# A change to a kernel

A Trainium2 kernel in raw Bass. Each change is traced through the code before it is run; then its result is given, and at the end why.

## The inputs

From the reference program:

~~~python
kernel_name = 'mk_adj_ffn_d4_adj_r2_1f68c5'
~~~

The reference program's inputs, by name, type and shape:

~~~text
x: float32 [1354, 256]
adj: float32 [1354, 1354]
L0_gnn_W_stack: float32 [2, 256, 512]
L0_ffn_Wr0: float32 [256, 4]
L0_ffn_W1_0: float32 [4, 256, 1024]
L0_ffn_b1_0: float32 [4, 1024]
L0_ffn_W2_0: float32 [4, 1024, 256]
L0_ffn_b2_0: float32 [4, 256]
L0_ffn_Wr1: float32 [256, 8]
L0_ffn_W1_1: float32 [8, 256, 1024]
L0_ffn_b1_1: float32 [8, 1024]
L0_ffn_W2_1: float32 [8, 1024, 256]
L0_ffn_b2_1: float32 [8, 256]
L1_gnn_W: float32 [256, 256]
L1_gnn_U: float32 [256, 256]
L1_ffn_ln_scale: float32 [256]
L1_ffn_ln_bias: float32 [256]
L1_ffn_shared_in_w: float32 [1024, 256]
L1_ffn_shared_out_w: float32 [256, 512]
L1_ffn_shared_out_b: float32 [256]
L1_ffn_expert_in_w: float32 [1024, 256]
L1_ffn_expert_out_weight: float32 [8, 256, 512]
L1_ffn_expert_out_bias: float32 [8, 256]
L1_ffn_group_gate_w: float32 [2, 256]
L1_ffn_expert_gate_w: float32 [8, 256]
L1_ffn_group_bias: float32 [2]
L1_ffn_expert_bias: float32 [8]
L2_gnn_W: float32 [256]
L2_ffn_gate_Wk: float32 [256, 256]
L2_ffn_gate_bk: float32 [256]
L2_ffn_expert_queries: float32 [8, 256]
L2_ffn_Wqkv: float32 [8, 768, 256]
L2_ffn_bqkv: float32 [8, 768]
L2_ffn_Wo: float32 [8, 256, 256]
L2_ffn_bo: float32 [8, 256]
L2_ffn_g1: float32 [8, 256]
L2_ffn_be1: float32 [8, 256]
L2_ffn_W1: float32 [8, 1024, 256]
L2_ffn_bf1: float32 [8, 1024]
L2_ffn_W2: float32 [8, 256, 1024]
L2_ffn_bf2: float32 [8, 256]
L2_ffn_g2: float32 [8, 256]
L2_ffn_be2: float32 [8, 256]
L3_gnn_W: float32 [256, 256]
L3_ffn_Wg: float32 [256, 8]
L3_ffn_W1: float32 [8, 256, 256]
L3_ffn_b1: float32 [8, 256]
L3_ffn_W2: float32 [8, 256, 256]
L3_ffn_b2: float32 [8, 256]
L3_ffn_gamma: float32 [8, 256]
L3_ffn_beta: float32 [8, 256]
~~~

## The kernel

This version passes the check below. Parts that the changes do not touch are left out, as marked.

~~~python
from contextlib import ExitStack
import numpy as np
import concourse.bass as bass
from concourse import mybir
F32 = mybir.dt.float32
F32R = mybir.dt.float32r
BF16 = mybir.dt.bfloat16
ALU = mybir.AluOpType
ACT = mybir.ActivationFunctionType
AX_X = mybir.AxisListType.X
P = 128
N = 1354
D = 256
KD = D // P
NB = -(-N // P)
NP = NB * P
CH = 3
CW = -(-N // CH)
NT = CH * CW
TG = [(0, 4), (4, 4), (8, 3)]
KCH = [(0, 512), (512, 512), (1024, N - 1024)]
BANK = 512
LN_EPS = 1e-5
BIG = 1e30
FF = 1024
FT = FF // P
# ... lines 27 to 30 left out
    def sb(self, name, shape, dt=F32):
        return self.ctx.enter_context(self.nc.sbuf_tensor(f"{self.tag}_{name}", shape, dt))
# ... lines 33 to 73 left out
def stage_norm(nc, g, tag, src, dst, dst_t, gain=None, shift=None):
    with ExitStack() as ctx:
# ... lines 76 to 115 left out
        def _(act):
# ... lines 117 to 120 left out
            for b0, nb in TG:
                for k in range(KD):
                    act.wait_ge(turned_full, t + 1)
                    into = dst_t[:, k, b0 * P:(b0 + nb) * P]
                    if gain is None:
                        nc.scalar.activation(into, turned[t % 4][:, 0:nb * P], ACT.Copy).then_inc(turned_read, 1)
                    else:
                        nc.scalar.activation(into, turned[t % 4][:, 0:nb * P], ACT.Identity, scale=gain[:, k:k + 1],
                                             bias=shift[:, k:k + 1]).then_inc(turned_read, 1)
                    t += 1
def stage_project(nc, g, tag, src_t, w_dram, feature_major, token_major):
    cols = w_dram.shape[1]
    tiles = [(c0 + j * P, target, j) for c0, target in feature_major for j in range(KD)]
    with ExitStack() as ctx:
# ... lines 135 to 147 left out
        def _(pool):
            for _, target in feature_major:
                nc.gpsimd.memset(target[:, :, NT:NP], 0.0).then_inc(pads_zero, 1)
            pool.wait_ge(pads_zero, len(feature_major))
        @block.tensor
        def _(pe):
            pe.wait_ge(w_loaded, 16)
            for t, (c0, _, _) in enumerate(tiles):
                if t >= 2:
                    pe.wait_ge([wide_read_act, wide_read_dve][t % 2], t // 2)
                for c in range(CH):
                    for k in range(KD):
                        last = nc.tensor.matmul(wide[t % 2][:, c, 0:CW], w[:, k, c0:c0 + P],
                                                src_t[:, k, c * CW:(c + 1) * CW], start=(k == 0), stop=(k == KD - 1))
# ... lines 162 to 171 left out
        def drain(eng, copy, parity, wide_read, row_read):
            for t, (_, target, j) in enumerate(tiles):
                if t % 2 == parity:
                    eng.wait_ge(wide_full, t + 1)
                    copy(target[:, j, 0:NT].rearrange("p (c n) -> p c n", c=CH), wide[t % 2][:, :, 0:CW])\
# ... lines 177 to 187 left out
def stage_graph_attention(nc, g, tag, q_t, k_t, v, finish, masked_rows=None):
    with ExitStack() as ctx:
        s = Pool(nc, ctx, tag)
        e = [s.sb(f"e{i}", [P, NP]) for i in range(2)]
# ... lines 192 to 216 left out
        def _(pool):
            for i in range(2):
                nc.gpsimd.memset(e[i][:, N:NP], 0.0).then_inc(e_pad, 1)
# ... lines 220 to 240 left out
        def _(pe):
            def score(b, c):
                if c == 0 and b >= 2:
                    pe.wait_ge(max_done if masked_rows is not None else exp_done, b - 1)
                k0, w = KCH[c]
                for k in range(KD):
                    last = nc.tensor.matmul(scores[b % 2][:, k0:k0 + w], q_t[:, k, b * P:(b + 1) * P],
                                            k_t[:, k, k0:k0 + w], start=(k == 0), stop=(k == KD - 1))
# ... lines 249 to 286 left out
        def _(dve):
            link = chain(dve, v_step)
            def row_max(b):
                dve.wait_ge(scores_full, b + 1)
                if masked_rows is None:
                    nc.vector.tensor_reduce(neg_max[:, b:b + 1], scores[b % 2][:, 0:N], AX_X, ALU.max, negate=True)\
                        .then_inc(max_done, 1)
                    return
                dve.wait_ge(bias_done, b + 1)
                if b >= 2:
                    dve.wait_ge(exp_done, b - 1)
                link(nc.vector.tensor_tensor(kept[b % 2][:], scores[b % 2][:, 0:N], rows[b % 2][:], ALU.add))
                nc.vector.tensor_reduce(neg_max[:, b:b + 1], kept[b % 2][:], AX_X, ALU.max, negate=True)\
                    .then_inc(max_done, 1)
            row_max(0)
            if masked_rows is not None:
                dve.wait_ge(self_added, NB)
            for b in range(NB):
                for c, (t0, n) in enumerate(TG):
# ... lines 306 to 311 left out
                if b + 1 < NB:
                    row_max(b + 1)
# ... lines 314 to 317 left out
def gat_layers(nc, g, w_stack):
    layers = w_stack.shape[0]
    for layer in range(layers):
        with ExitStack() as ctx:
            s = Pool(nc, ctx, f"gat{layer}")
            wh_t, ws_t, wh = s.sb("wh_t", [P, KD, NP]), s.sb("ws_t", [P, KD, NP]), s.sb("wh", [P, NB, D])
# ... lines 324 to 337 left out
def masked_attention(nc, g, w, u, adj):
    with ExitStack() as ctx:
        s = Pool(nc, ctx, "nbr")
        h_t, hu_t, h = s.sb("h_t", [P, KD, NP]), s.sb("hu_t", [P, KD, NP]), s.sb("h", [P, NB, D])
# ... lines 342 to 373 left out
def stage_route(nc, g, tag, src_t, gate, width, rule, weights, mask, bias=None, keys=None):
    with ExitStack() as ctx:
# ... lines 376 to 385 left out
        if keys is not None:
            wk = s.sb("wk", [P, KD, D])
            bk = s.sb("bk", [P, KD])
            keys_t = s.sb("keys_t", [P, KD, NP])
# ... lines 390 to 402 left out
        if keys is not None:
            @block.gpsimd
            def _(pool):
                nc.gpsimd.memset(keys_t[:, :, NT:NP], 0.0).then_inc(pads, 1)
        @block.tensor
        def _(pe):
            pe.wait_ge(w_loaded, 16 * loads)
            seen = src_t
            if keys is not None:
                for j in range(KD):
                    for c in range(CH):
                        for k in range(KD):
                            last = nc.tensor.matmul(wide[j][:, c, 0:CW], wk[:, k, j * P:(j + 1) * P],
                                                    src_t[:, k, c * CW:(c + 1) * CW], start=(k == 0), stop=(k == KD - 1))
# ... lines 417 to 426 left out
        def _(act):
            if keys is not None:
                act.wait_ge(w_loaded, 16 * loads)
                for j in range(KD):
                    act.wait_ge(keys_full, j + 1)
                    nc.scalar.activation(keys_t[:, j, 0:NT].rearrange("p (c n) -> p c n", c=CH), wide[j][:, :, 0:CW],
# ... lines 433 to 436 left out
        def _(dve):
# ... lines 438 to 440 left out
            if rule == "grouped":
# ... lines 442 to 444 left out
                first, second = c1, c2
                link(nc.vector.tensor_tensor(first, logits[:, :, 8], logits[:, :, 9], ALU.is_ge))
                link(nc.vector.tensor_scalar(second, first, -1.0, 1.0, ALU.mult, ALU.add))
                chosen, other, exps = work[0][:, :, 0:4], work[1][:, :, 0:4], work[3][:, :, 0:4]
                link(nc.vector.tensor_tensor(chosen, logits[:, :, 0:4], over(first, 4), ALU.mult))
# ... lines 450 to 457 left out
                for i, group in enumerate((first, second)):
# ... lines 459 to 475 left out
def stage_spread(nc, g, tag, coefficients, width, table_dram, acc, add, mask=None, mask_dram=None):
    with ExitStack() as ctx:
        s = Pool(nc, ctx, tag)
        table = s.sb("table", [width, D])
        turned_sb = s.sb("turned_sb", [width, NP])
        mask_sb = s.sb("mask_sb", [width, NP])
# ... lines 482 to 488 left out
        def _(sync):
            sync.dma_start(table[:], table_dram).then_inc(loaded, 16)
            if mask is not None:
                sync.wait_ge(turned_read, 2 * CH)
                sync.dma_start(mask_dram[0:width, :], mask_sb[:, 0:NT]).then_inc(stored, 16)
                sync.wait_ge(stored, 16)
        @block.tensor
        def _(pe):
            for src, into in ((coefficients, turned), (mask, mask_ps)):
                if src is None:
                    continue
                for c, (b0, n) in enumerate(TG):
                    for b in range(b0, b0 + n):
                        last = nc.tensor.transpose(into[:, c, (b - b0) * P:(b - b0 + 1) * P], src[:, b, :], g.ident[:])
# ... lines 503 to 511 left out
        def _(act):
            n_read = 0
            for src, into, sb in ((coefficients, turned, turned_sb), (mask, mask_ps, mask_sb)):
                if src is None:
                    continue
                for c, (b0, n) in enumerate(TG):
                    n_read += 1
                    act.wait_ge(turned_full, n_read)
                    nc.scalar.activation(sb[:, b0 * P:(b0 + n) * P], into[:, c, 0:n * P], ACT.Copy).then_inc(turned_read, 1)
# ... lines 521 to 528 left out
def stage_experts(nc, g, tag, src_t, w1_dram, b1_dram, w2_dram, weights, acc, mask_dram=None, norm=None):
    experts, _, hidden = w1_dram.shape
    ht = hidden // P
    with ExitStack() as ctx:
# ... lines 533 to 535 left out
        h = s.sb("h", [P, ht, NP])
# ... lines 537 to 541 left out
        if mask_dram is not None:
            mask = s.sb("mask", [P, NT])
            xm = s.sb("xm", [P, KD, NT])
# ... lines 545 to 585 left out
        def _(pool):
            nc.gpsimd.memset(h[:, :, NT:NP], 0.0).then_inc(h_pad, 1)
            if mask_dram is not None:
                def apply_mask():
                    for k in range(KD):
                        nc.gpsimd.tensor_tensor(xm[:, k, :], src_t[:, k, 0:NT], mask[:], ALU.mult).then_inc(masked, 1)
# ... lines 592 to 610 left out
        def _(pe):
            pe.wait_ge(h_pad, 1)
            with pe.Fori(0, experts) as e:
# ... lines 614 to 616 left out
                for f in range(ht):
                    pe.wait_ge(wide_read, ht * e + (f + 1))
                    for c in range(CH):
                        for k in range(KD):
                            last = nc.tensor.matmul(wide[f % 2][:, c, 0:CW], w1[:, k, f * P:(f + 1) * P],
                                                    x_in[:, k, c * CW:(c + 1) * CW], start=(k == 0), stop=(k == KD - 1))
# ... lines 623 to 625 left out
                for b in range(NB):
                    slot = row[b % 2]
                    pe.wait_ge(row_read, NB * e + max(b + 1, 2))
                    for f in range(ht):
                        last = nc.tensor.matmul(slot[:, 0:D], h[:, f, b * P:(b + 1) * P], w2[:, f, :],
# ... lines 631 to 633 left out
        def _(act):
            act.sem_inc(wide_read, 2)
            act.wait_ge(b1_loaded, 16)
            with act.Fori(0, experts) as e:
                for f in range(ht):
                    act.wait_ge(wide_full, ht * e + (f + 1))
                    nc.scalar.activation(h[:, f, 0:NT].rearrange("p (c n) -> p c n", c=CH), wide[f % 2][:, :, 0:CW],
# ... lines 641 to 686 left out
def two_level_experts(nc, g, a):
    with ExitStack() as ctx:
        s = Pool(nc, ctx, "lv")
        h0 = s.sb("h0", [P, NB, D])
        for level, experts in enumerate((a["L0_ffn_Wr0"].shape[1], a["L0_ffn_Wr1"].shape[1])):
# ... lines 692 to 711 left out
def stage_aggregate(nc, g, tag, values, width, finish):
    with ExitStack() as ctx:
        s = Pool(nc, ctx, tag)
        part = [s.sb(f"part{i}", [P, NB, width], BF16) for i in range(3)]
# ... lines 716 to 720 left out
        def _(dve):
            link = chain(dve, v_step)
            for b0, n in TG:
                v, r = values[:, b0:b0 + n, :], rest[:, b0:b0 + n, :]
                hi, mid, lo = (p[:, b0:b0 + n, :] for p in part)
                link(nc.vector.tensor_copy(hi, v))
                link(nc.vector.tensor_tensor(r, v, hi, ALU.subtract))
                link(nc.vector.tensor_copy(mid, r))
                nc.vector.tensor_tensor(lo, r, mid, ALU.subtract).then_inc(split, 1)
# ... lines 730 to 733 left out
        def _(pe):
            for b in range(NB):
                if b >= 4:
                    pe.wait_ge(out_read, b - 3)
                for t in range(NB):
# ... lines 739 to 741 left out
                    for i in range(3):
                        last = nc.tensor.matmul(out[b % 4][:, 0:width], g.adj_t[:, t, b * P:(b + 1) * P],
                                                part[i][:, t, :], start=(t == 0 and i == 0),
# ... lines 745 to 803 left out
def stage_hyperbolic_values(nc, g, prod, values):
    with ExitStack() as ctx:
        s = Pool(nc, ctx, "hypv")
        x_norm, m_norm, clipped, log_plus, log_minus, series, square, at, factor, gamma = (
            s.sb(n, [P, NB]) for n in ("x_norm", "m_norm", "clipped", "log_plus", "log_minus", "series", "square",
                                       "at", "factor", "gamma"))
# ... lines 810 to 813 left out
        def _(act):
# ... lines 815 to 829 left out
            hand(nc.scalar.activation(at[:], at[:], ACT.Tanh))
# ... lines 831 to 835 left out
        def _(dve):
# ... lines 837 to 846 left out
            artanh(link, nc, clipped[:], log_plus[:], log_minus[:], series[:], square[:], at[:])
            hand(nc.vector.tensor_tensor(at[:], at[:], factor[:], ALU.mult))
            take()
            link(nc.vector.reciprocal(factor[:], m_norm[:]))
            link(nc.vector.tensor_tensor(factor[:], factor[:], at[:], ALU.mult))
# ... lines 852 to 864 left out
def stage_hyperbolic_end(nc, g, gathered):
    with ExitStack() as ctx:
        s = Pool(nc, ctx, "hype")
        inv, sq, root, n, clipped, log_plus, log_minus, series, square, at, factor, scale = (
            s.sb(nm, [P, NB]) for nm in ("inv", "sq", "root", "n", "clipped", "log_plus", "log_minus", "series",
                                         "square", "at", "factor", "scale"))
# ... lines 871 to 876 left out
        def _(act):
# ... lines 878 to 894 left out
            hand(nc.scalar.activation(at[:], at[:], ACT.Tanh))
# ... lines 896 to 911 left out
            hand(nc.scalar.activation(at[:], root[:], ACT.Tanh))
        @block.vector
        def _(dve):
# ... lines 915 to 935 left out
            artanh(link, nc, clipped[:], log_plus[:], log_minus[:], series[:], square[:], at[:])
            hand(nc.vector.tensor_tensor(at[:], at[:], alpha, ALU.mult))
            take()
            link(nc.vector.reciprocal(n[:], n[:]))
            link(nc.vector.tensor_tensor(at[:], at[:], n[:], ALU.mult))
            link(nc.vector.tensor_tensor(factor[:], factor[:], at[:], ALU.mult))
            link(nc.vector.tensor_tensor(root[:], sq[:], at[:], ALU.mult))
            link(nc.vector.tensor_tensor(root[:], root[:], at[:], ALU.mult))
# ... lines 944 to 947 left out
            artanh(link, nc, clipped[:], log_plus[:], log_minus[:], series[:], square[:], at[:])
            link(nc.vector.reciprocal(root[:], root[:]))
            link(nc.vector.tensor_tensor(at[:], at[:], root[:], ALU.mult))
            link(nc.vector.tensor_tensor(scale[:], factor[:], at[:], ALU.mult))
# ... lines 952 to 957 left out
            link(nc.vector.tensor_tensor(at[:], at[:], root[:], ALU.mult))
            for b in range(NB):
                link(nc.vector.scalar_tensor_tensor(out=g.x[:, b, :], in0=r[:, b, :], scalar=at[:, b:b + 1],
# ... lines 961 to 963 left out
def stage_gated_hidden(nc, g, tag, src_t, w_drams, h):
    pairs = [(i, j) for i in range(len(w_drams)) for j in range(HT)]
    with ExitStack() as ctx:
        s = Pool(nc, ctx, tag)
        w = [s.sb(f"w{i}", [P, KD, 2 * HID]) for i in range(len(w_drams))]
        gate = [s.sb(f"gate{i}", [P, NT]) for i in range(2)]
# ... lines 970 to 975 left out
        def _(sync):
            for i, dram in enumerate(w_drams):
                sync.dma_start(w[i][:], dram.rearrange("(k p) o -> p k o", p=P)).then_inc(w_loaded[i], 16)
        @block.gpsimd
        def _(pool):
            nc.gpsimd.memset(h[:, :, NT:NP], 0.0).then_inc(pad, 1)
            pool.wait_ge(pad, 1)
        @block.tensor
        def _(pe):
            for t, (i, j) in enumerate(pairs):
                if j == 0:
                    pe.wait_ge(w_loaded[i], 16)
                for half, (full, read) in enumerate(((a_full, gate_done), (b_full, h_done))):
                    if t:
                        pe.wait_ge(read, t)
                    for c in range(CH):
                        for k in range(KD):
                            last = nc.tensor.matmul(wide[half][:, c, 0:CW],
                                                    w[i][:, k, half * HID + j * P:half * HID + (j + 1) * P],
                                                    src_t[:, k, c * CW:(c + 1) * CW], start=(k == 0), stop=(k == KD - 1))
                    last.then_inc(full, 1)
        @block.scalar
        def _(act):
            for t in range(len(pairs)):
# ... lines 1000 to 1002 left out
                nc.scalar.activation(gate[t % 2][:].rearrange("p (c n) -> p c n", c=CH), wide[0][:, :, 0:CW], ACT.Silu)\
                    .then_inc(gate_done, 1)
        @block.vector
        def _(dve):
            for t in range(len(pairs)):
                dve.wait_ge(b_full, t + 1)
                dve.wait_ge(gate_done, t + 1)
                nc.vector.tensor_tensor(h[:, t, 0:NT].rearrange("p (c n) -> p c n", c=CH), wide[1][:, :, 0:CW],
# ... lines 1011 to 1062 left out
def shared_and_routed(nc, g, a):
    experts = a["L1_ffn_expert_gate_w"].shape[0]
    with ExitStack() as ctx:
# ... lines 1066 to 1085 left out
        h = s.sb("h", [P, 2 * HT, NP])
        stage_gated_hidden(nc, g, "srh", g.xn_t, [a["L1_ffn_shared_in_w"], a["L1_ffn_expert_in_w"]], h)
        stage_routed_out(nc, g, "sro", h, a["L1_ffn_shared_out_w"], a["L1_ffn_expert_out_weight"], weights, experts)
HEADS = 8
HD = D // HEADS
PAIRS = HEADS // 2
QR = 3 * HD
STEPS = CH * NB
UNITS = 2 * STEPS
RING = 3
# ... lines 1096 to 1102 stand in the diff
F_UNITS = 2 * FT
V_LINKS = CH * PAIRS + 2 * NB + 1 + 2 * NB + 2
def shares(items, slots):
    items = list(items)
    return [[m for n, m in enumerate(items) if n * slots // len(items) == i] for i in range(slots)]
FRONT_F2 = shares(range(0, 24), 6) + shares(range(46, MAX_CHUNKS), 5)
FRONT_F1 = shares(range(24, 46), F_UNITS)
def slab(nc, s, name, width):
    at = -(-nc.sbuf_base // 32) * 32
    s.sb(name, [P, width])
    assert nc.sbuf_base == at + 4 * width, (nc.sbuf_base, at, width)
    return at
def stage_transformer_experts(nc, g, a, weights, acc):
    experts = a["L2_ffn_Wqkv"].shape[0]
    with ExitStack() as ctx:
        s = Pool(nc, ctx, "tx")
        wqkv, wo = s.sb("wqkv", [P, KD, 3 * D]), s.sb("wo", [P, KD, D])
        w1, w2 = s.sb("w1", [P, KD, FF]), s.sb("w2", [P, FT, D])
        bv = s.sb("bv", [P, D])
# ... lines 1122 to 1134 stand in the diff
        x1_t = nc.alloc_sbuf_tensor_at("tx_x1t", [P, KD, NP], F32, offset=at2)
        p = s.sb("p", [P, PRING, CW])
        x1 = s.sb("x1", [P, NB, D])
        inv_sum = s.sb("inv_sum", [2 * HD, 2, CW])
        chunk_max = s.sb("chunk_max", [P, MAX_TILES, CH])
        neg_max = s.sb("neg_max", [P, MAX_TILES])
        m_hi, m_lo = s.sb("m_hi", [MAX_TILES, P], F32R), s.sb("m_lo", [MAX_TILES, P], F32R)
        ones = s.sb("ones", [P, HD])
        key_bias = s.sb("key_bias", [P, 1])
# ... lines 1144 to 1147 left out
        bank = s.ps("bank", [P, 8, BANK])
        wide = [bank[:, 0:3, :], bank[:, 3:6, :]]
        row = [bank[:, 6, :], bank[:, 7, :]]
        front_loaded, w_loaded, cols_loaded = s.sem("front_loaded"), s.sem("w_loaded"), s.sem("cols_loaded")
        ops_loaded = [s.sem("ops_loaded_even"), s.sem("ops_loaded_odd")]
        max_loaded, const_made = s.sem("max_loaded"), s.sem("const_made")
        qk_full, v_full, max_full, turned_max, s_full, pv_done = (
            s.sem(n) for n in ("qk_full", "v_full", "max_full", "turned_max", "s_full", "pv_done"))
# ... lines 1156 to 1166 left out
            body(0, False, True)
            with eng.Fori(1, experts - 1) as e:
                body(e, True, True)
            body(experts - 1, True, False)
        block = ctx.enter_context(nc.Block())
        nc.disable_value_cache = True
        @block.sync
        def _(sync):
            def load_front(e):
# ... lines 1176 to 1188 stand in the diff
                load_pair(1)
# ... lines 1190 to 1200 stand in the diff
                    sync.wait_ge(qk_full, 4 * e + 4)
                    load_front(e + 1)
                if before:
                    sync.wait_ge(f2_full, NB * e)
                sync.dma_start(wo[:], a["L2_ffn_Wo"][e].rearrange("(k p) o -> p k o", p=P)).then_inc(w_loaded, 16)
                sync.dma_start(w1[:], a["L2_ffn_W1"][e].rearrange("(k p) o -> p k o", p=P)).then_inc(w_loaded, 16)
                sync.dma_start(w2[:], a["L2_ffn_W2"][e].rearrange("(f p) o -> p f o", p=P)).then_inc(w_loaded, 16)
                if before:
                    sync.wait_ge(rows_used, e)
# ... lines 1210 to 1212 left out
                for pair in (2, 3):
                    sync.wait_ge(pv_done, PAIRS * STEPS * e + (pair - 1) * STEPS)
                    load_pair(pair)
                    load_max(e, pair)
                if after:
                    load_first_pairs(e + 1)
            load_front(0)
            sync.dma_start(cols[:], a["L2_ffn_cols"]).then_inc(cols_loaded, 16)
            sync.wait_ge(const_made, 4)
            load_first_pairs(0)
            over_experts(sync, body)
        @block.gpsimd
# ... lines 1225 to 1231 stand in the diff
            nc.gpsimd.memset(key_bias[:], 0.0).then_inc(key_zero, 1)
            pool.wait_ge(key_zero, 1)
            nc.gpsimd.affine_select(out=key_bias[:], in_=key_bias[:], compare_op=ALU.is_gt, fill=-BIG,
                                    base=N - (NB - 1) * P, pattern=[[0, 1]], channel_multiplier=-1)\
                .then_inc(const_made, 1)
            pool.sem_inc(z_used, 2)
            def add_result(e):
                for b in range(NB):
                    z_b = z[b % 2]
# ... lines 1241 to 1246 left out
            def body(e, before, after):
                pool.wait_ge(qk_full, 4 * e + 3)
                pool.sem_inc(pool_seen, 1)
                nc.gpsimd.memset(ctx_t[:, :, NT:NP], 0.0).then_inc(pads_zero, 1)
                if before:
# ... lines 1252 to 1261 left out
        def _(pe):
            def project(e, tile):
                c0 = (tile % 2) * D + (tile // 2) * P
                for c in range(CH):
                    for k in range(KD):
                        last = nc.tensor.matmul(wide[tile % 2][:, c, 0:CW], wqkv[:, k, c0:c0 + P],
                                                g.xn_t[:, k, c * CW:(c + 1) * CW], start=(k == 0), stop=(k == KD - 1))
                last.then_inc(qk_full, 1)
            def project_v(e, b):
                if b >= 2:
                    pe.wait_ge(v_read, NB * e + (b - 1))
                for k in range(KD):
                    last = nc.tensor.matmul(row[b % 2][:, 0:D], g.xn_t[:, k, b * P:(b + 1) * P],
                                            wqkv[:, k, 2 * D:3 * D], start=(k == 0), stop=(k == KD - 1))
                last.then_inc(v_full, 1)
            def max_scores(e, pair, m):
# ... lines 1278 to 1284 stand in the diff
                        pe.wait_ge(lo_done, 4 * e + 4)
                    else:
                        pe.wait_ge(m_lo_done, PAIRS * e + pair)
# ... lines 1288 to 1302 stand in the diff
                    u = UNITS * pair + 2 * step + i
# ... lines 1304 to 1311 stand in the diff
                chunk = CH * pair + c
                u = UNITS * pair + 2 * step
                if t == 0 and chunk >= 2:
                    pe.wait_ge(ctx_done, CH * PAIRS * e + (chunk - 1))
                if t == 0 and chunk == 0:
                    pe.wait_ge(v_read, NB * e + NB)
                    if before:
                        pe.wait_ge(f2_added, NB * e)
                pe.wait_ge(exp_done, PAIRS * UNITS * e + (u + 2))
                for i in range(2):
                    head = 2 * pair + i
                    for j, lhs in enumerate((v[:, t, head * HD:(head + 1) * HD], ones[:])):
                        lane = HD * (i + 2 * j)
                        last = nc.tensor.matmul(row[chunk % 2][lane:lane + HD, 0:CW], lhs, p[:, (u + i) % PRING, :],
# ... lines 1326 to 1333 stand in the diff
                    for step in range(STEPS):
                        if step + 1 < STEPS:
                            scores(e, pair, step + 1)
                        elif pair + 1 < PAIRS:
                            scores(e, pair + 1, 0)
                        chunks = MAX_AT.get(step, []) if pair + 1 < PAIRS else []
                        for m in chunks[:1]:
                            max_scores(e, pair + 1, m)
                        mix(e, pair, step, before)
                        for m in chunks[1:]:
# ... lines 1344 to 1349 stand in the diff
                for b in range(NB):
                    if b >= 2:
                        pe.wait_ge(wo_read, NB * e + (b - 1))
                    for k in range(KD):
                        last = nc.tensor.matmul(row[b % 2][:, 0:D], ctx_t[:, k, b * P:(b + 1) * P], wo[:, k, :],
# ... lines 1355 to 1362 stand in the diff
                for b0, nb in TG:
                    for k in range(KD):
                        if n >= 2:
                            pe.wait_ge(x1t_done, 6 * e + (n - 1))
                        for b in range(b0, b0 + nb):
                            if k == 0:
                                pe.wait_ge(y_done, NB * e + (b + 1))
                            last = nc.tensor.transpose(row[n % 2][:, (b - b0) * P:(b - b0 + 1) * P],
                                                       x1[:, b, k * P:(k + 1) * P], g.ident[:])
# ... lines 1372 to 1374 left out
                if after:
# ... lines 1376 to 1378 left out
                for i, (b0, nb) in enumerate(HALVES):
                    w = nb * P // 2
                    for n in range(F_UNITS):
                        t, c = n // 2, n % 2
                        if f >= RING:
                            pe.wait_ge(h_done, 2 * F_UNITS * e + (f - RING + 1))
                        for k in range(KD):
                            c0 = b0 * P + c * w
                            last = nc.tensor.matmul(bank[:, f % RING, 0:w], w1[:, k, t * P:(t + 1) * P],
# ... lines 1388 to 1390 left out
                        if after and i == 0 and 3 <= n < 3 + NB:
                            project_v(e + 1, n - 3)
                        if after and i == 1:
                            for m in FRONT_F1[n]:
                                max_scores(e + 1, 0, m)
                    pe.wait_ge(h_done, 2 * F_UNITS * e + f)
                    for b in range(b0, b0 + nb):
                        if b == 0 and after:
                            pe.wait_ge(v_read, NB * (e + 1) + NB)
# ... lines 1400 to 1413 stand in the diff
            project(0, 1)
            for b in range(NB):
# ... lines 1416 to 1430 stand in the diff
                u = UNITS * pair + 2 * step + i
                act.wait_ge(s_full, PAIRS * UNITS * e + (u + 1))
                if u >= PRING:
                    act.wait_ge(pv_done, PAIRS * STEPS * e + (u // 2 - 1))
                bias = dict(bias=key_bias[:]) if step % NB == NB - 1 else {}
                nc.scalar.activation(p[:, u % PRING, :], bank[:, u % RING, 0:CW], ACT.Exp, scale=HD ** -0.5, **bias)\
                    .then_inc(exp_done, 1)
# ... lines 1438 to 1444 stand in the diff
                nc.scalar.activation(z[b % 2][:], x1[:, b, :], ACT.Identity, scale=scale[:, b:b + 1],
# ... lines 1446 to 1451 stand in the diff
                        for i in range(2):
                            exponent(e, pair, step, i)
                        if before and pair == 0 and step == 3:
                            act.wait_ge(scaled, e)
                        if before and pair == 0 and step % 2 and 0 <= (step - 3) // 2 < NB:
                            weighted(e - 1, (step - 3) // 2)
                        if step == TURN_STEP + 1 and pair + 1 < PAIRS:
                            high_max(e, pair + 1)
                act.wait_ge(stats_done, 2 * e + 1)
                nc.scalar.activation(std[:], mean_var[:, :, 1], ACT.Sqrt, bias=g.eps[:]).then_inc(std_done, 1)
                if after:
# ... lines 1463 to 1465 left out
                for b0, nb in TG:
                    for k in range(KD):
                        act.wait_ge(x1t_full, 6 * e + (n + 1))
                        act.sem_inc(act_seen, 1)
                        c = 2 * KD + FT + k
# ... lines 1471 to 1475 left out
                for b0, nb in HALVES:
                    w = nb * P // 2
                    for n in range(F_UNITS):
                        t, c = n // 2, n % 2
                        act.wait_ge(f1_full, 2 * F_UNITS * e + (f + 1))
                        act.sem_inc(act_seen, 1)
                        nc.scalar.activation(h[:, t, c * w:(c + 1) * w], bank[:, f % RING, 0:w], ACT.Gelu,
                                             bias=cols[:, bass.ds(e, 1), 2 * KD + t]).then_inc(h_done, 1)
                        f += 1
# ... lines 1485 to 1499 stand in the diff
                weighted(experts - 1, b)
        @block.vector
        def _(dve):
            n, base = [0], [0]
            def link(instruction):
                n[0] += 1
# ... lines 1506 to 1517 stand in the diff
                    dve.wait_ge(front_loaded, 32 * e + 32)
                dve.wait_ge(v_full, NB * e + (b + 1))
                nc.vector.tensor_tensor(v[:, b, :], row[b % 2][:, 0:D], bv[:], ALU.add).then_inc(v_read, 1)
            def row_max(e, pair, m):
                dve.wait_ge(max_full, PAIRS * MAX_CHUNKS * e + (MAX_CHUNKS * pair + m + 1))
                nc.vector.tensor_reduce(chunk_max[:, m // CH, m % CH:m % CH + 1], bank[:, 3 + m % RING, 0:KCH[m % CH][1]],
                                        AX_X, ALU.max, negate=True).then_inc(max_done, 1)
            def join_max(e, pair):
                dve.wait_ge(max_done, PAIRS * MAX_CHUNKS * e + MAX_CHUNKS * (pair + 1))
                nc.vector.tensor_reduce(neg_max[:], chunk_max[:], AX_X, ALU.min).then_inc(joined_max, 1)
            def low_max(e, pair):
                dve.wait_ge(m_hi_done, PAIRS * e + (pair + 1))
                nc.vector.tensor_tensor(m_lo[:], bank[0:MAX_TILES, 3, 0:P], m_hi[:], ALU.subtract).then_inc(m_lo_done, 1)
            def normalise(e, pair, c):
                chunk = CH * pair + c
                out = row[chunk % 2]
                dve.wait_ge(pv_done, PAIRS * STEPS * e + NB * (chunk + 1))
                link(nc.vector.reciprocal(inv_sum[:, chunk % 2, :], out[2 * HD:4 * HD, 0:CW]))
                lane = 2 * HD * (pair % 2)
                nc.vector.tensor_tensor(ctx_t[lane:lane + 2 * HD, pair // 2, c * CW:(c + 1) * CW], out[0:2 * HD, 0:CW],
                                        inv_sum[:, chunk % 2, :], ALU.mult).then_inc(ctx_done, 1)
            def statistics():
                dve.sem_inc(v_seen, 1)
                for b in range(NB - 1):
                    nc.vector.bn_aggr(mean_var[:, b, :], stats[:, b, :]).then_inc(aggr_step, 1)
# ... lines 1543 to 1548 stand in the diff
                        chunks = MAX_AT.get(step, []) if pair + 1 < PAIRS else []
                        for m in chunks:
                            row_max(e, pair + 1, m)
                        if step == TURN_STEP and pair + 1 < PAIRS:
                            join_max(e, pair + 1)
                        if step % NB == NB - 1 and step < STEPS - 1:
                            normalise(e, pair, step // NB)
                        if step == TURN_STEP + 1 and pair + 1 < PAIRS:
                            low_max(e, pair + 1)
                    normalise(e, pair, CH - 1)
                for b in range(NB):
                    dve.wait_ge(wo_full, NB * e + (b + 1))
                    if b == 0 and before:
# ... lines 1562 to 1572 left out
                if after:
                    low(e + 1, 0)
                    low(e + 1, 1)
                    for b in range(NB):
                        read_v(e + 1, b)
                def row_end(b):
                    dve.wait_ge(gelu_done, NB * e + (b + 1))
                    dve.wait_ge(x1_done, NB * e + (b + 1))
                    link(nc.vector.tensor_tensor(x1[:, b, :], tmp[b % 2][:], x1[:, b, :], ALU.add))
                    link(nc.vector.bn_stats(stats[:, b, :], x1[:, b, :]))
                for i, (b0, nb) in enumerate(HALVES):
                    if i == 1 and after:
                        for t in range(F_UNITS):
# ... lines 1586 to 1600 stand in the diff
                link(nc.vector.tensor_tensor(scale[:], std[:], weights[:, :, bass.ds(e, 1)].rearrange("p b o -> p (b o)"),
                                             ALU.mult))
                nc.vector.scalar_tensor_tensor(out=shift[:], in0=mean_var[:, :, 0], scalar=-1.0, in1=scale[:],
                                               op0=ALU.mult, op1=ALU.mult).then_inc(scaled, 1)
            def counted_body(e, before, after):
                n[0] = 0
                base[0] = V_LINKS * e
                body(e, before, after)
                assert n[0] == V_LINKS, n[0]
            dve.wait_ge(cols_loaded, 16)
            low(0, 0)
            low(0, 1)
            for b in range(NB):
                read_v(0, b)
# ... lines 1615 to 1621 stand in the diff
        s = Pool(nc, ctx, "te")
        experts = a["L2_ffn_Wqkv"].shape[0]
        weights, mask = s.sb("weights", [P, NB, experts]), s.sb("mask", [P, NB, experts])
        stage_route(nc, g, "ter", g.xn_t, a["L2_ffn_expert_queries"], experts, "keys", weights, mask,
                    keys=(a["L2_ffn_gate_Wk"], a["L2_ffn_gate_bk"]))
        stage_spread(nc, g, "tes", weights, experts, a["L2_ffn_be2"], g.x, True)
        stage_transformer_experts(nc, g, a, weights, g.x)
class Global:
    pass
# ... lines 1631 to 1649 left out
def program(nc, a, out, start=0, stop=8):
    with ExitStack() as ctx:
# ... lines 1652 to 1656 left out
        g.xn_t = s.sb("xn_t", [P, KD, NP])
# ... lines 1658 to 1661 left out
        g.mask_dram = nc.dram_tensor("expert_masks", [8, NT], F32, kind="Internal").ap()
# ... lines 1663 to 1671 left out
        for i in range(start, stop):
            stage_clear(nc)
            stage_norm(nc, g, f"ln{i}", g.x, g.xn, g.xn_t)
            if i % 2 == 0:
                with ExitStack() as inner:
                    g.adj_t = Pool(nc, inner, f"g{i}").sb("adj_t", [P, NB, NP], BF16)
# ... lines 1678 to 1684 left out
def lay_out(inputs):
    a = {name: np.ascontiguousarray(np.asarray(v)) for name, v in inputs.items()}
    x, adj = a.pop("x"), a.pop("adj")
    a["x"] = np.zeros((NP, D), x.dtype)
    a["x"][:N] = x
    a["adj"] = np.zeros((NP, N), adj.dtype)
    a["adj"][:N] = adj
    a["adj_t"] = np.zeros((NP, NP), adj.dtype)
# ... lines 1693 to 1712 left out
def kernel(**inputs):
# ... lines 1714 to 1717 left out
    for name, array in lay_out(inputs).items():
        arrays[f"in_{name}"] = array
        args[name] = nc.dram_tensor(f"in_{name}", array.shape, mybir.dt.from_np(array.dtype), kind="ExternalInput").ap()
    out = nc.dram_tensor("out_x", (N, D), F32, kind="ExternalOutput").ap()
# ... lines 1722 to 1724 left out
~~~

## The check

Each version is built for the chip and then run in the instruction-level simulator with its race detector on. The run must end, and the outputs must be finite and agree with the reference within bounds. A version can fail by a data race, a semaphore race, a deadlock, NaN or inf, wrong values, a read of memory that it has not written, or a refusal by the build. The simulator fills memory that was never written with NaN and refuses most reads of bytes that still belong to an earlier tile. The race detector takes semaphore waits and drains, with what follows from them, as order. Queue order serves between TensorE's matmuls and transposes, except in the row-tile case below; on another engine it does not order a compute instruction's write after an earlier compute instruction's read, whatever the distance. It also counts as data races, when nothing orders them, two engines on one PSUM bank and 32-partition quadrant, reads included; two matmuls from different row tiles of one tiling mode into one bank and quadrant; and two Pool instructions in which different Q7 cores both read or both write the same 16 partitions, the cores being counted from each operand's start partition. A wait on an engine's compute instruction covers its earlier compute instructions. Most reads of SBUF or PSUM bytes last written under another tensor's name are refused, padding included.

## Change 1, to the kernel above

~~~diff
--- before.py
+++ after.py
@@ -1096,7 +1096,7 @@
 PRING = 4
 MAX_TILES = 2 * NB
 MAX_CHUNKS = MAX_TILES * CH
-TURN_STEP = STEPS - 3
+TURN_STEP = STEPS - 5
 MAX_STEPS = [s for s in range(4, TURN_STEP + 1) if s % NB > 1]
 MAX_AT = {s: [m for m in range(MAX_CHUNKS) if m * len(MAX_STEPS) // MAX_CHUNKS == i] for i, s in enumerate(MAX_STEPS)}
 HALVES = [(0, 6), (6, 5)]
@@ -1122,13 +1122,12 @@
         rows = s.sb("rows", [P, 5, D])
         bo, bf2, g2, be1_row, g1_row = (rows[:, i, :] for i in range(5))
         cols = s.sb("cols", [P, experts, 2 * KD + FT + 2 * KD])
-        hi_a, lo_a = s.sb("hi_a", [P, 2, NT], F32R), s.sb("lo_a", [P, 2, NT], F32R)
+        parts_a = s.sb("parts_a", [P, 4, NT], F32R)
         half = HALVES[0][1] * P
         at = slab(nc, s, "slab", FT * half)
-        hi_b = nc.alloc_sbuf_tensor_at("tx_hi_b", [P, 2, NT], F32R, offset=at)
-        lo_b = nc.alloc_sbuf_tensor_at("tx_lo_b", [P, 2, NT], F32R, offset=at + 2 * NT * 4)
+        parts_b = nc.alloc_sbuf_tensor_at("tx_parts_b", [P, 4, NT], F32R, offset=at)
         h = nc.alloc_sbuf_tensor_at("tx_h", [P, FT, half], F32, offset=at)
-        ops = s.sb("ops", [P, 4, 2, NP], F32R)
+        ops = s.sb("ops", [P, 2, 4, NP], F32R)
         v = s.sb("v", [P, NB, D])
         at2 = slab(nc, s, "slab2", KD * NP)
         ctx_t = nc.alloc_sbuf_tensor_at("tx_ctx", [P, KD, NP], F32, offset=at2)
@@ -1176,13 +1175,12 @@
                 sync.dma_start(wqkv[:], a["L2_ffn_Wqkv"][e].rearrange("(k p) o -> p k o", p=P)).then_inc(front_loaded, 16)
                 sync.dma_start(bv[:], a["L2_ffn_bv"][e].partition_broadcast(P)).then_inc(front_loaded, 16)
             def load_pair(pair):
-                hi, lo = (hi_a, lo_a) if pair < 2 else (hi_b, lo_b)
+                parts = parts_a if pair < 2 else parts_b
                 for head in (2 * pair, 2 * pair + 1):
                     lanes = slice(HD * (head % 4), HD * (head % 4) + HD)
-                    for kind, parts in enumerate(((hi, lo, hi), (hi, hi, lo))):
-                        for i, part in enumerate(parts):
-                            sync.dma_start(ops[HD * i:HD * (i + 1), head % 4, kind, 0:NT].bitcast(F32),
-                                           part[lanes, kind, :].bitcast(F32)).then_inc(ops_loaded[pair % 2], 16)
+                    for i, two in enumerate((slice(1, 3), slice(0, 3, 2), slice(1, 4, 2))):
+                        sync.dma_start(ops[HD * i:HD * (i + 1), :, head % 4, 0:NT].bitcast(F32),
+                                       parts[lanes, two, :].bitcast(F32)).then_inc(ops_loaded[pair % 2], 16)
             def load_first_pairs(e):
                 sync.wait_ge(lo_done, 4 * e + 2)
                 load_pair(0)
@@ -1190,11 +1188,10 @@
             def load_max(e, pair):
                 sync.wait_ge(m_hi_done, PAIRS * e + (pair + 1))
                 sync.wait_ge(m_lo_done, PAIRS * e + (pair + 1))
-                for i in range(2):
-                    head = 2 * pair + i
-                    for r, part in enumerate((m_hi, m_lo)):
-                        sync.dma_start(ops[QR + r:QR + r + 1, head % 4, 0, :].bitcast(F32),
-                                       part[i * NB:(i + 1) * NB, :].bitcast(F32)).then_inc(max_loaded, 16)
+                slot = 2 * pair % 4
+                for r, part in enumerate((m_hi, m_lo)):
+                    sync.dma_start(ops[QR + r:QR + r + 1, 0, slot:slot + 2, :].bitcast(F32),
+                                   part[:].bitcast(F32)).then_inc(max_loaded, 16)
             def body(e, before, after):
                 load_max(e, 0)
                 if after:
@@ -1225,7 +1222,7 @@
         def _(pool):
             nc.gpsimd.memset(ones[:], 1.0).then_inc(const_made, 1)
             pool.wait_ge(const_made, 1)
-            nc.gpsimd.memset(ops[QR:QR + 2, :, 1, :].bitcast(F32), 1.0).then_inc(const_made, 1)
+            nc.gpsimd.memset(ops[QR:QR + 2, 1, :, :].bitcast(F32), 1.0).then_inc(const_made, 1)
             pool.wait_ge(const_made, 2)
             nc.gpsimd.memset(ops[0:QR, :, :, NT:NP].bitcast(F32), 0.0).then_inc(const_made, 1)
             pool.wait_ge(const_made, 3)
@@ -1278,7 +1275,7 @@
                 tile, c = m // CH, m % CH
                 head, b = 2 * pair + tile // NB, tile % NB
                 if m == 0:
-                    pe.wait_ge(ops_loaded[pair % 2], 384 * e + 192 * (pair // 2 + 1))
+                    pe.wait_ge(ops_loaded[pair % 2], 192 * e + 96 * (pair // 2 + 1))
                     if pair == 0:
                         pe.wait_ge(lo_done, 4 * e + 2)
                     elif pair == 1:
@@ -1288,15 +1285,15 @@
                 if m >= RING:
                     pe.wait_ge(max_done, PAIRS * MAX_CHUNKS * e + (MAX_CHUNKS * pair + m - RING + 1))
                 k0, w = KCH[c]
-                nc.tensor.matmul(bank[:, 3 + m % RING, 0:w], ops[0:QR, head % 4, 0, b * P:(b + 1) * P],
-                                 ops[0:QR, head % 4, 1, k0:k0 + w], start=True, stop=True).then_inc(max_full, 1)
+                nc.tensor.matmul(bank[:, 3 + m % RING, 0:w], ops[0:QR, 0, head % 4, b * P:(b + 1) * P],
+                                 ops[0:QR, 1, head % 4, k0:k0 + w], start=True, stop=True).then_inc(max_full, 1)
             def turn_max(e, pair):
                 pe.wait_ge(joined_max, PAIRS * e + (pair + 1))
                 nc.tensor.transpose(bank[0:MAX_TILES, 3, 0:P], neg_max[:], g.ident[:]).then_inc(turned_max, 1)
             def scores(e, pair, step):
                 c, t = step // NB, step % NB
                 if step == 0:
-                    pe.wait_ge(max_loaded, 64 * PAIRS * e + 64 * (pair + 1))
+                    pe.wait_ge(max_loaded, 32 * PAIRS * e + 32 * (pair + 1))
                     if pair == 0:
                         pe.wait_ge(lo_done, 4 * e + 3)
                 for i in range(2):
@@ -1304,8 +1301,8 @@
                     if u >= RING:
                         pe.wait_ge(exp_done, PAIRS * UNITS * e + (u - RING + 1))
                     slot = (2 * pair + i) % 4
-                    nc.tensor.matmul(bank[:, u % RING, 0:CW], ops[0:QR + 2, slot, 1, t * P:(t + 1) * P],
-                                     ops[0:QR + 2, slot, 0, c * CW:(c + 1) * CW], start=True, stop=True)\
+                    nc.tensor.matmul(bank[:, u % RING, 0:CW], ops[0:QR + 2, 1, slot, t * P:(t + 1) * P],
+                                     ops[0:QR + 2, 0, slot, c * CW:(c + 1) * CW], start=True, stop=True)\
                         .then_inc(s_full, 1)
             def mix(e, pair, step, before):
                 c, t = step // NB, step % NB
@@ -1326,8 +1323,9 @@
                                                 start=(t == 0), stop=(t == NB - 1), tile_position=(0, lane))
                 last.then_inc(pv_done, 1)
             def body(e, before, after):
+                project(e, 2)
+                turn_max(e, 0)
                 pe.wait_ge(m_lo_done, PAIRS * e + 1)
-                project(e, 2)
                 project(e, 3)
                 scores(e, 0, 0)
                 for pair in range(PAIRS):
@@ -1344,6 +1342,9 @@
                             max_scores(e, pair + 1, m)
                         if step == TURN_STEP + 1 and pair + 1 < PAIRS:
                             turn_max(e, pair + 1)
+                if after:
+                    pe.wait_ge(front_loaded, 32 * e + 64)
+                    project(e + 1, 0)
                 pe.wait_ge(w_loaded, 64 * e + 64)
                 pe.wait_ge(ctx_done, CH * PAIRS * e + CH * PAIRS)
                 pe.wait_ge(pads_zero, e + 1)
@@ -1355,8 +1356,6 @@
                                                 start=(k == 0), stop=(k == KD - 1))
                     last.then_inc(wo_full, 1)
                 if after:
-                    pe.wait_ge(front_loaded, 32 * (e + 1) + 32)
-                    project(e + 1, 0)
                     project(e + 1, 1)
                 pe.wait_ge(wo_read, NB * e + NB)
                 n = 0
@@ -1400,14 +1399,15 @@
                         if b >= 2:
                             pe.wait_ge(f2_added, NB * e + (b - 1))
                         for t in range(FT):
+                            if after and t % 2:
+                                for m in FRONT_F2[b][t // 2:t // 2 + 1]:
+                                    max_scores(e + 1, 0, m)
                             last = nc.tensor.matmul(row[b % 2][:, 0:D], h[:, t, (b - b0) * P:(b - b0 + 1) * P],
                                                     w2[:, t, :], start=(t == 0), stop=(t == FT - 1))
                         last.then_inc(f2_full, 1)
                         if after:
-                            for m in FRONT_F2[b]:
+                            for m in FRONT_F2[b][FT // 2:]:
                                 max_scores(e + 1, 0, m)
-                if after:
-                    turn_max(e + 1, 0)
             pe.wait_ge(const_made, 4)
             pe.wait_ge(front_loaded, 32)
             project(0, 0)
@@ -1416,15 +1416,14 @@
                 project_v(0, b)
             for m in range(MAX_CHUNKS):
                 max_scores(0, 0, m)
-            turn_max(0, 0)
             over_experts(pe, body)
         @block.scalar
         def _(act):
             def high(e, tile):
-                into = (hi_a, hi_b)[tile // 2]
+                into = (parts_a, parts_b)[tile // 2]
                 act.wait_ge(qk_full, 4 * e + (tile + 1))
                 act.sem_inc(act_seen, 1)
-                nc.scalar.activation(into[:, tile % 2, :].rearrange("p (c n) -> p c n", c=CH),
+                nc.scalar.activation(into[:, 1 + tile % 2, :].rearrange("p (c n) -> p c n", c=CH),
                                      wide[tile % 2][:, :, 0:CW], ACT.Identity,
                                      bias=cols[:, bass.ds(e, 1), (tile % 2) * KD + tile // 2]).then_inc(hi_done, 1)
             def exponent(e, pair, step, i):
@@ -1438,7 +1437,7 @@
             def high_max(e, pair, first=False):
                 act.wait_ge(turned_max, PAIRS * e + (pair + 1))
                 if not first:
-                    act.wait_ge(max_loaded, 64 * PAIRS * e + 64 * pair)
+                    act.wait_ge(max_loaded, 32 * PAIRS * e + 32 * pair)
                 nc.scalar.activation(m_hi[:], bank[0:MAX_TILES, 3, 0:P], ACT.Copy).then_inc(m_hi_done, 1)
             def weighted(e, b):
                 act.wait_ge(z_used, 2 * NB * e + max(2 * b, 2))
@@ -1446,6 +1445,7 @@
                                      bias=shift[:, b:b + 1]).then_inc(z_full, 1)
             def body(e, before, after):
                 high(e, 2)
+                high_max(e, 0, first=not before)
                 high(e, 3)
                 for pair in range(PAIRS):
                     for step in range(STEPS):
@@ -1485,15 +1485,12 @@
                     for b in range(b0, b0 + nb):
                         act.wait_ge(f2_added, NB * e + (b + 1))
                         nc.scalar.activation(tmp[b % 2][:], tmp[b % 2][:], ACT.Gelu).then_inc(gelu_done, 1)
-                if after:
-                    high_max(e + 1, 0)
                 act.wait_ge(stats_done, 2 * e + 2)
                 nc.scalar.activation(std[:], mean_var[:, :, 1], ACT.Sqrt, bias=g.eps[:]).then_inc(std_done, 1)
             act.wait_ge(cols_loaded, 16)
             act.wait_ge(const_made, 4)
             high(0, 0)
             high(0, 1)
-            high_max(0, 0, first=True)
             over_experts(act, body)
             act.wait_ge(scaled, experts)
             for b in range(NB):
@@ -1506,12 +1503,12 @@
                 instruction.then_inc(v_step, 1)
                 dve.wait_ge(v_step, base[0] + n[0])
             def low(e, tile):
-                hi, lo = ((hi_a, lo_a), (hi_b, lo_b))[tile // 2]
+                parts = (parts_a, parts_b)[tile // 2]
                 dve.wait_ge(hi_done, 4 * e + (tile + 1))
-                nc.vector.scalar_tensor_tensor(out=lo[:, tile % 2, :].rearrange("p (c n) -> p c n", c=CH),
+                nc.vector.scalar_tensor_tensor(out=parts[:, 3 * (tile % 2), :].rearrange("p (c n) -> p c n", c=CH),
                                                in0=wide[tile % 2][:, :, 0:CW],
                                                scalar=cols[:, bass.ds(e, 1), (tile % 2) * KD + tile // 2],
-                                               in1=hi[:, tile % 2, :].rearrange("p (c n) -> p c n", c=CH),
+                                               in1=parts[:, 1 + tile % 2, :].rearrange("p (c n) -> p c n", c=CH),
                                                op0=ALU.add, op1=ALU.subtract).then_inc(lo_done, 1)
             def read_v(e, b):
                 if b == 0:
@@ -1543,6 +1540,7 @@
                 nc.vector.bn_aggr(mean_var[:, NB - 1, :], stats[:, NB - 1, :]).then_inc(stats_done, 1)
             def body(e, before, after):
                 low(e, 2)
+                low_max(e, 0)
                 low(e, 3)
                 for pair in range(PAIRS):
                     for step in range(STEPS):
@@ -1586,15 +1584,17 @@
                             for m in FRONT_F1[t]:
                                 row_max(e + 1, 0, m)
                     for b in range(b0, b0 + nb):
+                        if after:
+                            for m in FRONT_F2[b][:FT // 2]:
+                                row_max(e + 1, 0, m)
                         dve.wait_ge(f2_full, NB * e + (b + 1))
                         nc.vector.tensor_tensor(tmp[b % 2][:], row[b % 2][:, 0:D], bf2, ALU.add).then_inc(f2_added, 1)
                         if after:
-                            for m in FRONT_F2[b]:
+                            for m in FRONT_F2[b][FT // 2:]:
                                 row_max(e + 1, 0, m)
+                        if after and b == NB - 1:
+                            join_max(e + 1, 0)
                         row_end(b)
-                if after:
-                    join_max(e + 1, 0)
-                    low_max(e + 1, 0)
                 statistics()
                 dve.wait_ge(std_done, 2 * e + 2)
                 link(nc.vector.reciprocal(std[:], std[:]))
@@ -1615,7 +1615,6 @@
             for m in range(MAX_CHUNKS):
                 row_max(0, 0, m)
             join_max(0, 0)
-            low_max(0, 0)
             over_experts(dve, counted_body)
 def transformer_experts(nc, g, a):
     with ExitStack() as ctx:
~~~

### Trace

1. The hunks in order.
 - `TURN_STEP` goes from 30 to 28, since STEPS = 3·11 = 33. `MAX_STEPS` and `MAX_AT` follow.
 - `hi_a`/`lo_a` become `parts_a` [P,4,NT] and `hi_b`/`lo_b` become `parts_b` on the slab shared with `h`. `ops` becomes [P,2,4,NP].
 - `load_pair` issues 3 DMAs per head and `load_max` issues 2 per pair. The counts for `ops_loaded` and `max_loaded` change.
 - The ones memset and the matmul operands use the new index order.
 - `turn_max`, `high_max` and `low_max` for pair 0 move from the end of an expert, and from the prologue, into the start of `body`. `project(e, 2)` now precedes the `m_lo_done` wait.
 - `project(e+1, 0)` moves to just after the pair loop.
 - `max_scores` is interleaved into the F2 matmuls. `row_max` moves before the `f2_full` wait, and `join_max` before the last `row_end`.

2. Space. NT = 1356. Two tiles of 2·1356·4 = 10848 bytes (339·32) become one of 21696. The slab is 8·768·4 = 24576, so `parts_b` fits. `ops` keeps its byte count, so nothing grows.

3. Do the slots mean the same thing? `high` writes slot `1 + tile % 2`, so hi q is 1 and hi k is 2. `low` writes `3 * (tile % 2)`, so lo q is 0 and lo k is 3. The three slices select (1,2), (0,2) and (1,3), which are (hi,hi), (lo,hi) and (hi,lo) for (q,k). The old lists were q (hi,lo,hi) and k (hi,hi,lo), which is the same content. Each slice has two entries, so the source is [32,2,1356], as is `ops[..., :, head % 4, 0:NT]`. All four slots are filled over NT columns before any DMA reads them, and `parts_b` is never read where only `h` was written.

4. `load_max`. The destination `ops[QR+r:QR+r+1, 0, slot:slot+2, :]` is 2·1408 = 2816 contiguous elements. The source `part[:]` is 22·128 = 2816. Row i·11+b lands at i·1408+b·128, which is head i, token block b. Partitions are stepped by dim 0 on both sides. The shapes differ in form, as the old [1,1408] against [11,128] did; contiguity lets this pair be regrouped too.

5. Counts. Per pair, 2 heads·3·16 = 96; each parity semaphore serves two pairs, so 192 per expert, matching `192 * e + 96 * (pair // 2 + 1)`. `max_loaded` gains 2·16 = 32 per pair and 128 per expert, matching `32 * PAIRS * e + 32 * (pair + 1)`. Could a later DMA's partial increments meet an earlier wait? `high_max` waits for `32 * PAIRS * e + 32 * pair` before the `m_hi_done` that lets the next `load_max` issue, so the previous total is complete. Pair 2's DMAs follow a `pv_done` wait, which comes after PE has passed pair 0's `ops_loaded` wait. No ambiguity is left.

6. The max schedule. `MAX_STEPS` is 4–10, 13–21 and 24–28, 21 steps for 66 chunks. m = 65 gives 65·21//66 = 20, the last index, so all are placed, with 63–65 at step 28. DVE joins at 28 after those `row_max` calls. PE turns at 29 after `mix(29)`, which waits on exponents that ACT issues before `high_max`. At step 30 `scores(31)` has u = 62 and 63 and needs 61 exponents, the last being the first of step 30, which ACT issues after `high_max`; PE has already issued `turn_max` by then. The circular wait that might be feared does not form.

7. Start of `body`. PE: `project(e, 2)` (banks 0–2), `turn_max` (bank 3), wait `m_lo_done`, `project(e, 3)` (banks 3–5). ACT: `high(2)`, `high_max(0)`, `high(3)`. DVE: `low(2)`, `low_max(0)`, `low(3)`. Each wait is met in that order.
 Is bank 0–2 free for `project(e, 2)` without the old wait? For e = 0, `max_scores` at m = 0 waited `lo_done` ≥ 2, so the tile 0 reads are done. For e > 0, `pe.wait_ge(h_done, 2 * F_UNITS * e + f)` stood before F2.
 Bank 3: `turn_max` waits `joined_max`, which follows all 66 `max_done`. ACT reads, DVE reads after `m_hi_done`, and PE writes again only after `m_lo_done`. No two engines meet there.

8. Writing `parts_b` over `h`: `high(e, 2)` waits `qk_full` 4e+3, incremented by `project(e, 2)`, issued after every F2 matmul of e−1. Matmuls complete in program order (the Trainium skill, TensorE page), so the reads of `h` are finished.

9. Small tiles across the longer gap. `chunk_max` and `neg_max`: `row_max(e, 1, …)` rewrites `chunk_max` after `join_max(e, 0)` read it. DVE order alone would not serve, but `low_max(e, 0)` stands between and waits `m_hi_done`, behind `turned_max`, behind `joined_max`. `m_hi` and `m_lo`: `high_max` at pair 0 of e ≥ 1 waits `max_loaded` 128e, so the old DMAs have read them. `first=not before` skips this only for e = 0.

10. Early `project(e+1, 0)`. It overwrites banks 0–2, which ACT's exponents read. The last `mix(e, 3, 32)` waited `exp_done` for u+2 = all 66 of the pair, so the reads are over. `front_loaded` 32e+64 equals 32(e+1)+32, and sync reaches `load_front` after `qk_full` 4e+4, which needs nothing later from PE. Rewriting `parts_a` by `high(e+1, 0)` follows `qk_full`, after PE had waited on pair 1's `ops_loaded`. The lines between it and F1 (1376–1378) are left out; F1 stays after `project(e+1, 1)` as printed.

11. F2 interleave. `FRONT_F2[b]` has 4 entries for every b (24/6, 20/5). Odd t = 1,3,5,7 take entries 0–3, and `[FT // 2:]` is empty. DVE runs `[:4]` before `f2_full`. For b = 0: chunks 0–3, chunk 3 waiting for `max_done` 1, which DVE supplies without needing `f2_full`. For b = 6: chunk 46 follows F1's 45. The last is 65 at b = 10, then `join_max`. Max chunks use banks 3–5 and the open accumulation is in 6 or 7, so `start=True` clears nothing of it.

12. Removed waits near `statistics`. `low_max` no longer stands before it, yet `dve.wait_ge(std_done, 2 * e + 2)` still orders `scale` and `shift` after ACT's earlier reads. `V_LINKS` is untouched, as none of the moved calls uses `link`.

13. Weighing. No fault was found on the printed lines. The riskiest new access is `turn_max`/`low_max` on bank 3 beside `project(e, 3)`, closed by `pe.wait_ge(m_lo_done, PAIRS * e + 1)` between them. The regrouped `load_max` DMA is the remaining doubt. The forecast is a pass.

Verdict before the run: it passes the check (chance of passing: 86 in 100).

### Result

The version passed the check.

## Why change 1 passed

A near version deadlocked:

~~~text
DeadlockException: Deadlock detected!
simulate(): machine quiescent with 51 timeline(s) still parked — deadlock:
  core 0 I-17760: parked on SemWait { wait: SyncWait { sync_type: semaphore, id: 180, ant_name: Some("tx_f2_added"), wait_mode: sem_ge_imm, wait_value: Some(1), wait_reg: None }, receive_overhead_ns: 8 }
  core 0 I-23364: parked on SemWait { wait: SyncWait { sync_type: semaphore, id: 160, ant_name: Some("tx_f2_full"), wait_mode: sem_ge_imm, wait_value: Some(1), wait_reg: None }, receive_overhead_ns: 7 }
[cut]
~~~

From that version to this one:

~~~diff
--- before.py
+++ after.py
@@ -1585,8 +1585,11 @@
                                 row_max(e + 1, 0, m)
                     for b in range(b0, b0 + nb):
+                        if after:
+                            for m in FRONT_F2[b][:FT // 2]:
+                                row_max(e + 1, 0, m)
                         dve.wait_ge(f2_full, NB * e + (b + 1))
                         nc.vector.tensor_tensor(tmp[b % 2][:], row[b % 2][:, 0:D], bf2, ALU.add).then_inc(f2_added, 1)
                         if after:
-                            for m in FRONT_F2[b]:
+                            for m in FRONT_F2[b][FT // 2:]:
                                 row_max(e + 1, 0, m)
                         if after and b == NB - 1:
~~~

The easiest place to break was the interleave inside the F2 accumulation. For odd `t`, PE runs `max_scores` for `FRONT_F2[b][t // 2:t // 2 + 1]`, so at `b` = 0 chunks 0 to 3 all precede `last.then_inc(f2_full, 1)`. Chunk 3 meets `if m >= RING:` with `RING = 3`, so it needs the `row_max` of chunk 0.

In the passing version DVE runs `for m in FRONT_F2[b][:FT // 2]:` before `dve.wait_ge(f2_full, NB * e + (b + 1))`, so that count arrives while the accumulation is still open.

The near version ran `row_max` only after that wait. DVE then needs `f2_full`, `f2_full` needs the matmul of `t` = 7 behind chunk 3, and chunk 3 needs DVE. The message fits: I-23364 is parked on `tx_f2_full` value 1, which is `NB * 0 + 1`, hence `e` = 0, `b` = 0. I-17760 waits for `tx_f2_added` value 1, likely ACT's Gelu. PE's own parked wait is cut from the message; it is likely `max_done`.

The rule comes from the code: a consumer whose result gates work inside a group must not first wait for that group's end. Four chunks per `b` and `FT // 2` = 4 leave the later slice empty. The accumulation stays in banks 6 and 7, the max chunks in banks 3 to 5. The simulator pass settles nothing about the chip.

The trace in hindsight. Step 11 decided it: it found that chunk 3's wait is supplied by `row_max` placed ahead of the `f2_full` wait, the exact lines the near version lacks.

One value in it is false: "chunk 3 waiting for `max_done` 1". The semaphore is cumulative, so with `max_scores(e + 1, 0, 3)` at `e` = 0 the wait is 4·66·1 + 1 = 265; 1 is only the count within that pair. The order it argued still holds.

Step 13's doubt about the regrouped `load_max` DMA is settled for the build and the simulator only; no chip run is shown. Step 10 rested in part on left-out lines, and said so.

To carry over. When work with its own ring wait is moved inside another accumulation group on PE, check that the engine freeing the ring does so before it waits for that group's completion semaphore.
